# Fused three-layer graph attention and expert feed-forward kernel in raw Bass: five hand-synchronised engine programs looping over pairs of batch items

A Trainium2 kernel in raw Bass, reviewed for correctness before it was run.

## The reference

~~~python
import numpy as np
import jax
import jax.numpy as jnp
def _softmax(x, axis=-1):
    return jax.nn.softmax(x, axis=axis)
def _gelu(x):
    return jax.nn.gelu(x, approximate=True)
def _silu(x):
    return jax.nn.silu(x)
def _sigmoid(x):
    return jax.nn.sigmoid(x)
def _layernorm(x, axis=-1, eps=1e-05):
    m = jnp.mean(x, axis=axis, keepdims=True)
    v = jnp.var(x, axis=axis, keepdims=True)
    return (x - m) / jnp.sqrt(v + eps)
def _scatter_add(tgt, idx, src, axis=0):
    return tgt.at[idx].add(src)
def _segment_sum(src, seg, n):
    return jax.ops.segment_sum(src, seg, n)
kernel_name = 'mk_adj_ffn_d1_adj_r2_69e2d6'
def setup_inputs(seed: int=0):
    np.random.seed(seed)
    _w = jnp.asarray
    def _rec_inputs():
        import jax
        import jax.numpy as jnp
        _gk = jax.random.key(seed)
        x = -0.0002928 + 1 * jax.random.normal(jax.random.fold_in(_gk, 1), (8, 1024, 256), jnp.float32)
        _a = jax.random.bernoulli(jax.random.fold_in(_gk, 2), 0.00195312, (8, 1024, 1024))
        adj = _a.astype(jnp.int32)
        return (x, adj)
    x, adj = _rec_inputs()
    def _L0_gnn_setup():
        import jax, jax.numpy as jnp
        import numpy as np
        L = 3
        D = 256
        B, N = (8, 512)
        EPS = 1e-05
        def layernorm(x, gamma, beta):
            mu = jnp.mean(x, axis=-1, keepdims=True)
            var = jnp.var(x, axis=-1, keepdims=True)
            return (x - mu) * jax.lax.rsqrt(var + EPS) * gamma + beta
        key = jax.random.key(seed)
        ks = jax.random.split(key, 12)
        s = 1.0 / np.sqrt(D)
        node_features = jax.random.normal(ks[0], (B, N, D), dtype=jnp.float32)
        adjacency_matrix = jax.random.randint(ks[1], (B, N, N), 0, 2, dtype=jnp.int32)
        return {'node_features': node_features, 'adjacency_matrix': adjacency_matrix, 'attn_w': jax.random.normal(ks[2], (L, 2 * D), dtype=jnp.float32) * (1.0 / np.sqrt(2 * D)), 'attn_b': jax.random.normal(ks[3], (L,), dtype=jnp.float32) * 0.01, 'W1': jax.random.normal(ks[4], (L, D, 4 * D), dtype=jnp.float32) * s, 'b1': jnp.zeros((L, 4 * D), dtype=jnp.float32), 'W2': jax.random.normal(ks[5], (L, 4 * D, D), dtype=jnp.float32) * (1.0 / np.sqrt(4 * D)), 'b2': jnp.zeros((L, D), dtype=jnp.float32), 'g1': jnp.ones((L, D), dtype=jnp.float32), 'beta1': jnp.zeros((L, D), dtype=jnp.float32), 'g2': jnp.ones((L, D), dtype=jnp.float32), 'beta2': jnp.zeros((L, D), dtype=jnp.float32)}
    _L0_gnn_all = _L0_gnn_setup()
    _L0_gnn_in = {k: v for k, v in _L0_gnn_all.items() if k in ('attn_w', 'attn_b', 'W1', 'b1', 'W2', 'b2', 'g1', 'beta1', 'g2', 'beta2')}
    del _L0_gnn_all
    def _L0_ffn_setup():
        import jax, jax.numpy as jnp
        import numpy as np
        MICRO_BATCHES = 2
        TOP_K = 2
        D = 256
        E = 8
        B, S = (8, 4096)
        key = jax.random.key(seed)
        ks = jax.random.split(key, 12)
        s = 0.02
        return {'x': jax.random.normal(ks[0], (B, S, D), dtype=jnp.float32), 'ln_g': jnp.ones((D,), jnp.float32), 'ln_b': jnp.zeros((D,), jnp.float32), 'attn_w': jax.random.normal(ks[1], (D, D), jnp.float32) * s, 'attn_b': jnp.zeros((D,), jnp.float32), 'gate_w': jax.random.normal(ks[2], (E, D), jnp.float32) * s, 'fc1_w': jax.random.normal(ks[3], (E, 4 * D, D), jnp.float32) * s, 'fc1_b': jnp.zeros((E, 4 * D), jnp.float32), 'fc2_w': jax.random.normal(ks[4], (E, D, 4 * D), jnp.float32) * s, 'fc2_b': jnp.zeros((E, D), jnp.float32), 'next_w': jax.random.normal(ks[5], (D, D), jnp.float32) * s, 'next_b': jnp.zeros((D,), jnp.float32)}
    _L0_ffn_all = _L0_ffn_setup()
    _L0_ffn_in = {k: v for k, v in _L0_ffn_all.items() if k in ('ln_g', 'ln_b', 'attn_w', 'attn_b', 'gate_w', 'fc1_w', 'fc1_b', 'fc2_w', 'fc2_b', 'next_w', 'next_b')}
    del _L0_ffn_all
    return {'x': x, 'adj': adj, 'L0_gnn_attn_w': _L0_gnn_in['attn_w'], 'L0_gnn_attn_b': _L0_gnn_in['attn_b'], 'L0_gnn_W1': _L0_gnn_in['W1'], 'L0_gnn_b1': _L0_gnn_in['b1'], 'L0_gnn_W2': _L0_gnn_in['W2'], 'L0_gnn_b2': _L0_gnn_in['b2'], 'L0_gnn_g1': _L0_gnn_in['g1'], 'L0_gnn_beta1': _L0_gnn_in['beta1'], 'L0_gnn_g2': _L0_gnn_in['g2'], 'L0_gnn_beta2': _L0_gnn_in['beta2'], 'L0_ffn_ln_g': _L0_ffn_in['ln_g'], 'L0_ffn_ln_b': _L0_ffn_in['ln_b'], 'L0_ffn_attn_w': _L0_ffn_in['attn_w'], 'L0_ffn_attn_b': _L0_ffn_in['attn_b'], 'L0_ffn_gate_w': _L0_ffn_in['gate_w'], 'L0_ffn_fc1_w': _L0_ffn_in['fc1_w'], 'L0_ffn_fc1_b': _L0_ffn_in['fc1_b'], 'L0_ffn_fc2_w': _L0_ffn_in['fc2_w'], 'L0_ffn_fc2_b': _L0_ffn_in['fc2_b'], 'L0_ffn_next_w': _L0_ffn_in['next_w'], 'L0_ffn_next_b': _L0_ffn_in['next_b']}
def reference(x, adj, L0_gnn_attn_w, L0_gnn_attn_b, L0_gnn_W1, L0_gnn_b1, L0_gnn_W2, L0_gnn_b2, L0_gnn_g1, L0_gnn_beta1, L0_gnn_g2, L0_gnn_beta2, L0_ffn_ln_g, L0_ffn_ln_b, L0_ffn_attn_w, L0_ffn_attn_b, L0_ffn_gate_w, L0_ffn_fc1_w, L0_ffn_fc1_b, L0_ffn_fc2_w, L0_ffn_fc2_b, L0_ffn_next_w, L0_ffn_next_b):
    import jax
    import jax.numpy as jnp
    def _L0_gnn_ref(node_features, adjacency_matrix, attn_w, attn_b, W1, b1, W2, b2, g1, beta1, g2, beta2):
        import jax, jax.numpy as jnp
        import numpy as np
        L = 3
        D = 256
        B, N = (8, 512)
        EPS = 1e-05
        def layernorm(x, gamma, beta):
            mu = jnp.mean(x, axis=-1, keepdims=True)
            var = jnp.var(x, axis=-1, keepdims=True)
            return (x - mu) * jax.lax.rsqrt(var + EPS) * gamma + beta
        n = adjacency_matrix.shape[-1]
        mask = adjacency_matrix.astype(jnp.float32) + jnp.eye(n, dtype=jnp.float32) > 0
        x = node_features
        d = x.shape[-1]
        for l in range(attn_w.shape[0]):
            si = x @ attn_w[l, :d]
            sj = x @ attn_w[l, d:]
            scores = si[:, :, None] + sj[:, None, :] + attn_b[l]
            scores = jnp.where(scores >= 0, scores, 0.2 * scores)
            scores = jnp.where(mask, scores, -jnp.inf)
            attn = jax.nn.softmax(scores, axis=-1)
            agg = jnp.einsum('bij,bjd->bid', attn, x)
            h = layernorm(x + agg, g1[l], beta1[l])
            ff = jax.nn.gelu(h @ W1[l] + b1[l], approximate=False) @ W2[l] + b2[l]
            x = layernorm(h + ff, g2[l], beta2[l])
        return x
    def _L0_ffn_ref(x, ln_g, ln_b, attn_w, attn_b, gate_w, fc1_w, fc1_b, fc2_w, fc2_b, next_w, next_b):
        import jax, jax.numpy as jnp
        import numpy as np
        MICRO_BATCHES = 2
        TOP_K = 2
        D = 256
        E = 8
        B, S = (8, 4096)
        b, s, d = x.shape
        xf = x.reshape(b * s, d)
        mu = jnp.mean(xf, axis=-1, keepdims=True)
        var = jnp.var(xf, axis=-1, keepdims=True)
        normed = (xf - mu) / jnp.sqrt(var + 1e-05) * ln_g + ln_b
        x_attn = normed @ attn_w.T + attn_b + xf
        logits = x_attn @ gate_w.T
        _scores, _indices = jax.lax.top_k(logits, TOP_K)
        e = fc1_w.shape[0]
        t = b * s // (MICRO_BATCHES * e)
        tok = x_attn.reshape(MICRO_BATCHES, e, t, d)
        h = jnp.einsum('meti,ehi->meth', tok, fc1_w) + fc1_b[None, :, None, :]
        h = jax.nn.gelu(h, approximate=False)
        y = jnp.einsum('meth,edh->metd', h, fc2_w) + fc2_b[None, :, None, :]
        yf = y.reshape(b * s, d)
        out = jax.nn.gelu(yf @ next_w.T + next_b, approximate=False)
        return out.reshape(b, s, d)
    x = x + _L0_gnn_ref(_layernorm(x, axis=-1), adj, L0_gnn_attn_w, L0_gnn_attn_b, L0_gnn_W1, L0_gnn_b1, L0_gnn_W2, L0_gnn_b2, L0_gnn_g1, L0_gnn_beta1, L0_gnn_g2, L0_gnn_beta2)
    x = x + _L0_ffn_ref(_layernorm(x, axis=-1), L0_ffn_ln_g, L0_ffn_ln_b, L0_ffn_attn_w, L0_ffn_attn_b, L0_ffn_gate_w, L0_ffn_fc1_w, L0_ffn_fc1_b, L0_ffn_fc2_w, L0_ffn_fc2_b, L0_ffn_next_w, L0_ffn_next_b)
    return x
_drawn_inputs = setup_inputs
def setup_inputs(seed=0):
    import zlib
    import numpy as np
    out = dict(_drawn_inputs(seed))
    spreads = {'L0_gnn_b1': (0.0, 0.1),
     'L0_gnn_b2': (0.0, 0.1),
     'L0_gnn_g1': (1.0, 0.2),
     'L0_gnn_beta1': (0.0, 0.1),
     'L0_gnn_g2': (1.0, 0.2),
     'L0_gnn_beta2': (0.0, 0.1),
     'L0_ffn_ln_g': (1.0, 0.6),
     'L0_ffn_ln_b': (0.0, 0.8),
     'L0_ffn_attn_b': (0.0, 0.8),
     'L0_ffn_fc1_b': (0.0, 0.8),
     'L0_ffn_fc2_b': (0.0, 0.8),
     'L0_ffn_next_b': (0.0, 0.8)}
    factors = {'L0_gnn_attn_b': 64.0,
     'L0_ffn_attn_w': 8.0,
     'L0_ffn_fc1_w': 4.951,
     'L0_ffn_fc2_w': 4.646,
     'L0_ffn_next_w': 3.646}
    for name, (base, spread) in spreads.items():
        noise = np.random.default_rng([zlib.crc32(name.encode()), seed]).standard_normal(out[name].shape)
        drawn = base * np.exp(spread * noise) if base else spread * noise
        out[name] = jnp.asarray(drawn.astype(out[name].dtype))
    for name, factor in factors.items():
        out[name] = (out[name] * factor).astype(out[name].dtype)
    return out
~~~

## The kernel

A first version; none has passed the check yet.

The kernel runs the whole reference in one launch. Four trips each take two batch items through three GNN layers, then through the layernorm, expert FFN and output projection. Softmax is factored as the larger of two exponentials, from PE-broadcast columns G and H with sj and 0.2·sj as activation bias. The masked row maximum comes from a multiply-max over adjacency rows, and a ones column in X supplies the denominator. Units of 512 rows are software-pipelined over PE, ACT, DVE, Pool and SP with counting semaphores, and GNN and expert weights rotate through three slots.

~~~python
from contextlib import ExitStack
import concourse.bass as bass
from concourse import mybir
P = 128
F32 = mybir.dt.float32
BF16 = mybir.dt.bfloat16
I32 = mybir.dt.int32
U8 = mybir.dt.uint8
ALU = mybir.AluOpType
ACT = mybir.ActivationFunctionType
AX = mybir.AxisListType
def adj_ffn_kernel(nc, x, adj, adj_t, attn_rows, attn_b, w1, b1, w2, rows, ffn_cols, attn_w, fc1, fc2, expert_cols,
                   next_w, next_b, eye, out):
    B, _, NT, D = x.shape
    N = NT * P
    L = w1.shape[0]
    KD = D // P
    HID = w1.shape[3]
    KH = HID // P
    PAIRS = B // 2
    UR = 4
    U = UR * P
    HALVES = NT // UR
    EPS = 1e-5
    SLOPE = 0.2
    GNN = L * 2 * HALVES
    FFN = 2 * HALVES
    UNITS = GNN + FFN
    PREPS = L * 2
    S_TILES = N // U
    WORK = PREPS * S_TILES + GNN * (KD + KH) + FFN * (2 * KD + KH)
    AGG = GNN * UR + FFN * (KD + UR)
    HIDS = UNITS * KH
    PT = GNN * NT
    ADJS = PREPS * NT
    WORK_BUFS, AGG_BUFS, HID_BUFS, ADJ_BUFS = 2, 2, 4, 2
    W_SLOTS = 3
    STAGES = L + HALVES
    def unit(g):
        return g // (2 * HALVES), g // HALVES % 2, g % HALVES
    S_AT = KH // 2
    def prep_after(g):
        l, b, half = unit(g)
        if half == 0 and b == 1 and l + 1 < L:
            return 2 * (l + 1)
        if half == 0 and b == 0 and l > 0:
            return 2 * l + 1
        return None
    s_tile_end, hT_end, front_end = {0: S_TILES, 1: 2 * S_TILES}, {}, {}
    tiles = 2 * S_TILES
    for g in range(GNN):
        hT_end[g] = tiles + KD
        if prep_after(g) is not None:
            s_tile_end[prep_after(g)] = tiles + KD + S_AT + 2 + S_TILES
            tiles += S_TILES
        tiles += KD + KH
    for f in range(FFN):
        if f == 0:
            tiles += 2 * KD
        front_end[f] = tiles
        tiles += KH + (2 * KD if f + 1 < FFN else 0)
    assert tiles == WORK
    with ExitStack() as ctx:
        def sb(name, shape, dt=F32):
            return ctx.enter_context(nc.sbuf_tensor(name, shape, dt))
        def sem(name):
            return ctx.enter_context(nc.semaphore(name))
        X = [sb(f"X{i}", [P, NT, D + 1]) for i in range(2)]
        mask = [sb(f"mask{i}", [P, NT, N], U8) for i in range(2)]
        prob = sb("prob", [P, 2, NT, U])
        branch = sb("branch", [P, NT, U])
        hid = sb("hid", [P, HID_BUFS, U])
        w1s = sb("w1s", [P, W_SLOTS, KD, HID])
        w2s = sb("w2s", [P, W_SLOTS, KH, D])
        h = sb("h", [P, UR, D])
        e = sb("e", [P, 2, UR, D])
        hT = sb("hT", [P, KD, U])
        s_row = sb("s_row", [P, N])
        adj_rows = sb("adj_rows", [P, ADJ_BUFS, N], I32)
        junk = sb("junk", [P, N], BF16)
        row_s = sb("row_s", [P, L, 5, D])
        attn_row = sb("attn_row", [P, L, 2, D])
        attn_bias = sb("attn_bias", [P, L])
        b1s = sb("b1s", [P, L, KH])
        ffn_col = sb("ffn_col", [P, 3, KD])
        exp_col = sb("exp_col", [P, HALVES, KH + KD])
        attn_ws = sb("attn_ws", [P, KD, D])
        next_ws = sb("next_ws", [P, KD, D])
        next_row = sb("next_row", [P, D])
        ident = sb("ident", [P, P])
        ident8 = sb("ident8", [P, P], U8)
        si = sb("si", [P, 2, NT])
        sj = sb("sj", [P, 2, NT])
        sj2 = sb("sj2", [P, 2, NT])
        G = sb("G", [P, 2, NT])
        H = sb("H", [P, 2, NT])
        c_col = sb("c_col", [P, NT])
        m_col = sb("m_col", [P, NT])
        u_col = sb("u_col", [P, NT])
        smin = sb("smin", [P, 1])
        rden = sb("rden", [P, UR, 1])
        stats = sb("stats", [P, NT, 6])
        mv = sb("mv", [P, NT, 2])
        var_e = sb("var_e", [P, NT])
        rstd = sb("rstd", [P, NT])
        neg_half = sb("neg_half", [P, NT])
        xfT = prob[:, 0, 0:KD, :]
        nT = prob[:, 0, KD:2 * KD, :]
        yT = prob[:, 0, 2 * KD:3 * KD, :]
        x_in = branch[:, :, :].rearrange("p (f a) (b d) -> p f (a b) d", f=FFN, d=D)
        agg = [ctx.enter_context(nc.psum_tensor(f"agg{i}", [P, 512], F32)) for i in range(2)]
        ff = [ctx.enter_context(nc.psum_tensor(f"ff{i}", [P, 512], F32)) for i in range(2)]
        work = [ctx.enter_context(nc.psum_tensor(f"work{i}", [P, 512], F32)) for i in range(2)]
        g_bc = ctx.enter_context(nc.psum_tensor("g_bc", [P, 512], F32))
        h_bc = ctx.enter_context(nc.psum_tensor("h_bc", [P, 512], F32))
        consts_in = sem("consts_in")
        x_loaded = sem("x_loaded")
        xin_loaded = sem("xin_loaded")
        mask_loaded = sem("mask_loaded")
        adj_loaded = [sem(f"adj_loaded{i}") for i in range(ADJ_BUFS)]
        w_loaded = [sem(f"w_loaded{i}") for i in range(STAGES)]
        stored = sem("stored")
        work_done = sem("work_done")
        work_moved = sem("work_moved")
        agg_done = sem("agg_done")
        agg_moved = sem("agg_moved")
        hid_used = sem("hid_used")
        ff_moved = sem("ff_moved")
        bcast_done = sem("bcast_done")
        exps_done = sem("exps_done")
        prob_ready = sem("prob_ready")
        s_ready = sem("s_ready")
        cols_ready = sem("cols_ready")
        adj_used = sem("adj_used")
        h_ready = sem("h_ready")
        var_ready = sem("var_ready")
        rstd_ready = sem("rstd_ready")
        hb_ready = sem("hb_ready")
        z_ready = sem("z_ready")
        x_ready = sem("x_ready")
        front_ready = sem("front_ready")
        o_gelu = sem("o_gelu")
        y_ready = sem("y_ready")
        dve_step = sem("dve_step")
        pool_step = sem("pool_step")
        consts_set = sem("consts_set")
        block = ctx.enter_context(nc.Block())
        NORMS = 2 + GNN * (UR + 1) + FFN * 2
        @block.sync
        def _(sp):
            for dst, src in ((row_s[:], rows.partition_broadcast(P)), (attn_row[:], attn_rows.partition_broadcast(P)),
                             (attn_bias[:], attn_b.partition_broadcast(P)), (b1s[:], b1), (ffn_col[:], ffn_cols),
                             (attn_ws[:], attn_w), (next_ws[:], next_w), (next_row[:], next_b.partition_broadcast(P)),
                             (ident[:], eye)):
                sp.dma_start(dst, src).then_inc(consts_in, 16)
            with sp.Fori(0, PAIRS) as p:
                def wait(semaphore, count):
                    sp.wait_ge(semaphore, count)
                    sp.wait_ge(consts_in, 16)
                def load_w(s):
                    slot = s % W_SLOTS
                    if s >= L:
                        wait(hid_used, p * HIDS + (s - L + 1) * 2 * HALVES * KH + HID_BUFS)
                    if s < L:
                        sp.dma_start(w1s[:, slot], w1[s]).then_inc(w_loaded[s], 16)
                        sp.dma_start(w2s[:, slot], w2[s]).then_inc(w_loaded[s], 16)
                    else:
                        j = p * HALVES + (s - L)
                        sp.dma_start(w1s[:, slot:slot + 1], fc1[bass.ds(j, 1)].rearrange("e p k n -> p e k n")).then_inc(w_loaded[s], 16)
                        sp.dma_start(w2s[:, slot:slot + 1], fc2[bass.ds(j, 1)].rearrange("e p k n -> p e k n")).then_inc(w_loaded[s], 16)
                        sp.dma_start(exp_col[:, s - L:s - L + 1], expert_cols[bass.ds(j, 1)].rearrange("e p n -> p e n")).then_inc(w_loaded[s], 16)
                def load_adj(k):
                    b = k % 2
                    for t in range(NT):
                        n = k * NT + t
                        wait(adj_used, p * ADJS + n + 1)
                        sp.dma_start(adj_rows[:, n % ADJ_BUFS:n % ADJ_BUFS + 1],
                                     adj[bass.ds(p + b * PAIRS, 1), t * P:(t + 1) * P, :].rearrange("o p n -> p o n"))\
                            .then_inc(adj_loaded[n % ADJ_BUFS], 16)
                for b in range(2):
                    sp.dma_start(X[b][:, :, 0:D], x[bass.ds(p + b * PAIRS, 1)].rearrange("o p t d -> p (o t) d"))\
                        .then_inc(x_loaded, 16)
                load_w(0)
                load_adj(0)
                load_adj(1)
                load_w(1)
                load_w(2)
                load_adj(2)
                load_adj(3)
                load_w(3)
                load_adj(4)
                load_adj(5)
                load_w(4)
                wait(prob_ready, p * PT + PT)
                for f in range(FFN):
                    b, half = f % 2, f // 2
                    sp.dma_start(x_in[:, f], x[bass.ds(p + b * PAIRS, 1), :, half * UR:(half + 1) * UR, :]
                                 .rearrange("o p t d -> p (o t) d")).then_inc(xin_loaded, 16)
                for f in range(FFN):
                    b, half = f % 2, f // 2
                    wait(y_ready, p * FFN * UR + (f + 1) * UR)
                    sp.dma_start(out[bass.ds(p + b * PAIRS, 1), :, half * UR:(half + 1) * UR, :]
                                 .rearrange("o p t d -> p (o t) d"), e[:, 1]).then_inc(stored, 16)
                wait(stored, p * FFN * 16 + FFN * 16)
        @block.gpsimd
        def _(pool):
            pool.memset(neg_half[:], -0.5).then_inc(consts_set, 1)
            pool.wait_ge(consts_set, 1)
            pool.dma_start(ident8[:], eye).then_inc(consts_in, 16)
            pool.wait_ge(consts_in, 160)
            with pool.Fori(0, PAIRS) as p:
                pool.sem_clear(pool_step)
                steps = [0]
                norms = [0]
                for b in range(2):
                    pool.dma_start(mask[b][:], adj_t[bass.ds(p + b * PAIRS, 1)].rearrange("o p t n -> p (o t) n"))\
                        .then_inc(mask_loaded, 16)
                def step(ins):
                    steps[0] += 1
                    ins.then_inc(pool_step, 1)
                    return steps[0]
                def power(a, b):
                    pool.wait_ge(var_ready, p * NORMS + norms[0] + 1)
                    pool.wait_ge(consts_set, 1)
                    n = step(pool.tensor_scalar(var_e[:, a:b], mv[:, a:b, 1], EPS, 1.0, ALU.add, ALU.mult))
                    pool.wait_ge(pool_step, n)
                    pool.tensor_tensor(rstd[:, a:b], var_e[:, a:b], neg_half[:, a:b], ALU.pow).then_inc(rstd_ready, 1)
                    norms[0] += 1
                def first_power(g):
                    for r in range(UR):
                        power(r, r + 1)
                def add_b2(g):
                    for r in range(UR):
                        pool.wait_ge(h_ready, p * GNN * UR + g * UR + r + 1)
                        pool.tensor_tensor(e[:, g % 2, r], h[:, r], row_s[:, unit(g)[0], 0], ALU.add).then_inc(hb_ready, 1)
                def affine(g):
                    l, b, half = unit(g)
                    for r in range(UR):
                        pool.wait_ge(z_ready, p * GNN * UR + g * UR + r + 1)
                        n = step(pool.tensor_tensor(e[:, g % 2, r], e[:, g % 2, r], row_s[:, l, 3], ALU.mult))
                        pool.wait_ge(pool_step, n)
                        pool.tensor_tensor(X[b][:, half * UR + r, 0:D], e[:, g % 2, r], row_s[:, l, 4], ALU.add)\
                            .then_inc(x_ready, 1)
                power(0, NT)
                power(0, NT)
                for g in range(GNN):
                    if g >= 1:
                        power(UR, 2 * UR)
                    first_power(g)
                    add_b2(g)
                    if g >= 1:
                        affine(g - 1)
                power(0, UR)
                power(0, UR)
                power(UR, 2 * UR)
                affine(GNN - 1)
                for f in range(FFN):
                    if f + 1 < FFN:
                        power(0, UR)
                        power(0, UR)
                    b, half = f % 2, f // 2
                    for r in range(UR):
                        pool.wait_ge(o_gelu, p * FFN * UR + f * UR + r + 1)
                        pool.tensor_tensor(e[:, 1, r], e[:, 1, r], X[b][:, half * UR + r, 0:D], ALU.add).then_inc(y_ready, 1)
        @block.vector
        def _(dve):
            for b in range(2):
                dve.memset(X[b][:, :, D:D + 1], 1.0).then_inc(consts_set, 1)
            dve.sem_inc(agg_moved, AGG_BUFS)
            dve.sem_inc(ff_moved, 1)
            dve.sem_inc(adj_used, ADJ_BUFS)
            dve.wait_ge(consts_in, 160)
            dve.wait_ge(consts_set, 3)
            with dve.Fori(0, PAIRS) as p:
                dve.sem_clear(dve_step)
                steps = [0]
                norms = [0]
                aggs = [0]
                def step(ins):
                    steps[0] += 1
                    ins.then_inc(dve_step, 1)
                    return steps[0]
                def need(n):
                    dve.wait_ge(dve_step, n)
                def ask_rstd(tiles):
                    ns = [step(dve.bn_stats(stats[:, t, :], src)) for t, src in tiles]
                    for (t, _), n in zip(tiles, ns):
                        need(n)
                        ins = dve.bn_aggr(mv[:, t, :], stats[:, t, :])
                    ins.then_inc(var_ready, 1)
                    norms[0] += 1
                    return norms[0]
                def normalise(dst, src, t):
                    return dve.tensor_scalar(dst, src, mv[:, t, 0:1], rstd[:, t:t + 1], ALU.subtract, ALU.mult)
                def dots(l, b, t, before):
                    if before is not None:
                        need(before)
                    for which, col in ((0, si), (1, sj)):
                        n = step(dve.tensor_tensor_reduce(junk[:, which * D:(which + 1) * D], X[b][:, t, 0:D], attn_row[:, l, which],
                                                          1.0, 0.0, ALU.mult, ALU.add, col[:, b, t:t + 1]))
                    return n
                def prepare(k):
                    l, b = k // 2, k % 2
                    dve.wait_ge(work_moved, p * WORK + s_tile_end[k] + WORK_BUFS)
                    need(step(dve.tensor_reduce(smin[:], s_row[:], AX.X, ALU.min)))
                    shifted = step(dve.tensor_scalar(s_row[:], s_row[:], smin[:], 1.0, ALU.subtract, ALU.add))
                    for t in range(NT):
                        n = k * NT + t
                        dve.wait_ge(adj_loaded[n % ADJ_BUFS], (p * ADJS + n - n % ADJ_BUFS) * (16 // ADJ_BUFS) + 16)
                        need(shifted)
                        dve.tensor_tensor_reduce(junk[:], adj_rows[:, n % ADJ_BUFS], s_row[:], 1.0, 0.0, ALU.mult, ALU.max,
                                                 u_col[:, t:t + 1]).then_inc(adj_used, 1)
                        dve.wait_ge(adj_used, p * ADJS + n + 1 + ADJ_BUFS)
                    need(step(dve.tensor_scalar(u_col[:], u_col[:], -1.0, smin[:], ALU.add, ALU.add)))
                    need(step(dve.tensor_tensor(u_col[:], u_col[:], sj[:, b], ALU.max)))
                    need(step(dve.tensor_scalar(c_col[:], si[:, b], attn_bias[:, l:l + 1], None, ALU.add)))
                    need(step(dve.tensor_tensor(u_col[:], u_col[:], c_col[:], ALU.add)))
                    need(step(dve.scalar_tensor_tensor(m_col[:], u_col[:], SLOPE, u_col[:], ALU.mult, ALU.max)))
                    step(dve.tensor_tensor(G[:, b], c_col[:], m_col[:], ALU.subtract))
                    step(dve.tensor_scalar(sj2[:, b], sj[:, b], SLOPE, None, ALU.mult))
                    dve.scalar_tensor_tensor(H[:, b], c_col[:], SLOPE, m_col[:], ALU.mult, ALU.subtract).then_inc(cols_ready, 1)
                def probabilities(g):
                    l, b, half = unit(g)
                    for t in range(NT):
                        dve.wait_ge(exps_done, p * PT + g * NT + t + 1)
                        need(step(dve.tensor_tensor(prob[:, g % 2, t], prob[:, g % 2, t], branch[:, t], ALU.max)))
                        dve.tensor_tensor(prob[:, g % 2, t], prob[:, g % 2, t], mask[b][:, t, half * U:(half + 1) * U], ALU.min)\
                            .then_inc(prob_ready, 1)
                def first_norm(g):
                    l, b, half = unit(g)
                    for r in range(UR):
                        bank = agg[aggs[0] % AGG_BUFS]
                        dve.wait_ge(agg_done, p * AGG + aggs[0] + 1)
                        need(step(dve.reciprocal(rden[:, r], bank[:, D:D + 1])))
                        dve.scalar_tensor_tensor(h[:, r], bank[:, 0:D], rden[:, r], X[b][:, half * UR + r, 0:D], ALU.mult, ALU.add)\
                            .then_inc(agg_moved, 1)
                        aggs[0] += 1
                        dve.wait_ge(agg_moved, p * AGG + aggs[0] + AGG_BUFS)
                        asked = ask_rstd([(r, h[:, r])])
                        dve.wait_ge(rstd_ready, p * NORMS + asked)
                        need(step(normalise(h[:, r], h[:, r], r)))
                        need(step(dve.tensor_tensor(h[:, r], h[:, r], row_s[:, l, 1], ALU.mult)))
                        dve.tensor_tensor(h[:, r], h[:, r], row_s[:, l, 2], ALU.add).then_inc(h_ready, 1)
                def second_sums(g):
                    dve.wait_ge(hid_used, p * HIDS + (g + 1) * KH + HID_BUFS)
                    dve.wait_ge(hb_ready, p * GNN * UR + (g + 1) * UR)
                    for r in range(UR):
                        ins = dve.tensor_tensor(e[:, g % 2, r], ff[r // 2][:, r % 2 * D:(r % 2 + 1) * D], e[:, g % 2, r], ALU.add)
                        if r < UR - 1:
                            step(ins)
                    ins.then_inc(ff_moved, 1)
                    dve.wait_ge(ff_moved, p * UNITS + g + 2)
                    return ask_rstd([(UR + r, e[:, g % 2, r]) for r in range(UR)])
                def second_norm(g, asked):
                    l, b, half = unit(g)
                    dve.wait_ge(rstd_ready, p * NORMS + asked)
                    for r in range(UR):
                        normalise(e[:, g % 2, r], e[:, g % 2, r], UR + r).then_inc(z_ready, 1)
                    if l + 1 < L:
                        n = None
                        for r in range(UR):
                            dve.wait_ge(x_ready, p * GNN * UR + g * UR + r + 1)
                            n = dots(l + 1, b, half * UR + r, n)
                        if half == HALVES - 1:
                            need(n)
                            dve.tensor_scalar(sj2[:, b], sj[:, b], SLOPE, None, ALU.mult).then_inc(s_ready, 1)
                            dve.wait_ge(s_ready, p * PREPS + (l + 1) * 2 + b + 1)
                def front(f):
                    b, half = f % 2, f // 2
                    a = half * UR
                    l_unit = GNN - 2 * HALVES + b * HALVES + half
                    dve.wait_ge(x_ready, p * GNN * UR + max(l_unit + 1, GNN - 1) * UR)
                    dve.wait_ge(xin_loaded, p * FFN * 16 + FFN * 16)
                    need(step(dve.tensor_tensor(X[b][:, a:a + UR, 0:D], X[b][:, a:a + UR, 0:D], x_in[:, f], ALU.add)))
                    asked = ask_rstd([(r, X[b][:, a + r, 0:D]) for r in range(UR)])
                    dve.wait_ge(rstd_ready, p * NORMS + asked)
                    for r in range(UR):
                        n = step(normalise(h[:, r], X[b][:, a + r, 0:D], r))
                    need(n)
                    asked = ask_rstd([(r, h[:, r]) for r in range(UR)])
                    dve.wait_ge(rstd_ready, p * NORMS + asked)
                    for r in range(UR):
                        ins = normalise(e[:, 0, r], h[:, r], r)
                        if r < UR - 1:
                            step(ins)
                    ins.then_inc(front_ready, 1)
                dve.wait_ge(x_loaded, p * 32 + 32)
                for b in range(2):
                    asked = ask_rstd([(t, X[b][:, t, 0:D]) for t in range(NT)])
                    dve.wait_ge(rstd_ready, p * NORMS + asked)
                    for t in range(NT):
                        n = step(normalise(X[b][:, t, 0:D], X[b][:, t, 0:D], t))
                    need(n)
                    for t in range(NT):
                        n = dots(0, b, t, n)
                    need(n)
                    dve.tensor_scalar(sj2[:, b], sj[:, b], SLOPE, None, ALU.mult).then_inc(s_ready, 1)
                    dve.wait_ge(s_ready, p * PREPS + b + 1)
                dve.wait_ge(mask_loaded, p * 32 + 32)
                for b in range(2):
                    for t in range(NT):
                        own = mask[b][:, t, t * P:(t + 1) * P]
                        n = step(dve.tensor_tensor(own, own, ident8[:], ALU.add))
                need(n)
                prepare(0)
                prepare(1)
                probabilities(0)
                for g in range(GNN):
                    l, b, half = unit(g)
                    if g >= 1:
                        asked = second_sums(g - 1)
                    first_norm(g)
                    if g >= 1:
                        second_norm(g - 1, asked)
                    k = prep_after(g)
                    if k is not None:
                        prepare(k)
                    if g + 1 < GNN:
                        probabilities(g + 1)
                dve.wait_ge(work_done, p * WORK + hT_end[GNN - 1])
                dve.wait_ge(hb_ready, p * GNN * UR + GNN * UR)
                front(0)
                asked = second_sums(GNN - 1)
                second_norm(GNN - 1, asked)
                for f in range(FFN):
                    for d in range(KD):
                        dve.wait_ge(agg_done, p * AGG + aggs[0] + 1)
                        dve.wait_ge(work_moved, p * WORK + front_end[f] + WORK_BUFS)
                        dve.scalar_tensor_tensor(xfT[:, d], agg[aggs[0] % AGG_BUFS][:, 0:U], ffn_col[:, 2, d:d + 1], xfT[:, d],
                                                 ALU.add, ALU.add).then_inc(agg_moved, 1)
                        aggs[0] += 1
                    if f + 1 < FFN:
                        front(f + 1)
                    dve.wait_ge(hid_used, p * HIDS + (GNN + f + 1) * KH + HID_BUFS)
                    for d in range(KD):
                        ins = dve.tensor_scalar(yT[:, d], ff[d][:, 0:U], exp_col[:, f // 2, KH + d:KH + d + 1], None, ALU.add)
                        if d < KD - 1:
                            step(ins)
                    ins.then_inc(ff_moved, 1)
                    for r in range(UR):
                        dve.wait_ge(agg_done, p * AGG + aggs[0] + 1)
                        if r == 0 and f > 0:
                            dve.wait_ge(stored, p * FFN * 16 + f * 16)
                        dve.tensor_tensor(e[:, 1, r], agg[aggs[0] % AGG_BUFS][:, 0:D], next_row[:], ALU.add).then_inc(agg_moved, 1)
                        aggs[0] += 1
                dve.wait_ge(dve_step, steps[0])
        @block.scalar
        def _(act):
            act.sem_inc(work_moved, WORK_BUFS)
            act.wait_ge(consts_in, 160)
            with act.Fori(0, PAIRS) as p:
                works = [0]
                def branches(g):
                    l, b, half = unit(g)
                    act.wait_ge(bcast_done, p * GNN + g + 1)
                    if g >= 2:
                        act.wait_ge(agg_done, p * AGG + (g - 1) * UR)
                    for t in range(NT):
                        act.activation(prob[:, g % 2, t], g_bc[:, 0:U], ACT.Exp, bias=sj[:, b, t:t + 1])
                        if g >= 1:
                            act.wait_ge(prob_ready, p * PT + (g - 1) * NT + t + 1)
                        act.activation(branch[:, t], h_bc[:, 0:U], ACT.Exp, bias=sj2[:, b, t:t + 1]).then_inc(exps_done, 1)
                def move(dst, **how):
                    n = works[0]
                    act.wait_ge(work_done, p * WORK + n + 1)
                    act.activation(dst, work[n % WORK_BUFS][:, 0:U], **how).then_inc(work_moved, 1)
                    works[0] += 1
                def hidden(u, k, bias):
                    act.wait_ge(hid_used, p * HIDS + u * KH + k + 1)
                    move(hid[:, k % HID_BUFS], func=ACT.Gelu, bias=bias)
                def s_rows(k):
                    for t in range(S_TILES):
                        move(s_row[:, t * U:(t + 1) * U], func=ACT.Copy)
                s_rows(0)
                act.wait_ge(cols_ready, p * PREPS + 1)
                s_rows(1)
                branches(0)
                for g in range(GNN):
                    l, b, half = unit(g)
                    if g + 1 < GNN:
                        branches(g + 1)
                    for d in range(KD):
                        move(hT[:, d], func=ACT.Copy)
                    for k in range(KH):
                        hidden(g, k, b1s[:, l, k:k + 1])
                        if k == S_AT + 1 and prep_after(g) is not None:
                            act.wait_ge(cols_ready, p * PREPS + prep_after(g))
                            s_rows(prep_after(g))
                def front(f):
                    for d in range(KD):
                        move(xfT[:, d], func=ACT.Copy)
                    for d in range(KD):
                        move(nT[:, d], func=ACT.Identity, scale=ffn_col[:, 0, d:d + 1], bias=ffn_col[:, 1, d:d + 1])
                front(0)
                aggs = GNN * UR
                for f in range(FFN):
                    for k in range(KH):
                        hidden(GNN + f, k, exp_col[:, f // 2, k:k + 1])
                    if f + 1 < FFN:
                        front(f + 1)
                    aggs += KD
                    for r in range(UR):
                        aggs += 1
                        act.wait_ge(agg_moved, p * AGG + aggs + AGG_BUFS)
                        act.activation(e[:, 1, r], e[:, 1, r], ACT.Gelu).then_inc(o_gelu, 1)
        @block.tensor
        def _(pe):
            pe.sem_inc(hid_used, HID_BUFS)
            pe.wait_ge(consts_in, 160)
            with pe.Fori(0, PAIRS) as p:
                works = [0]
                aggs = [0]
                def work_bank():
                    pe.wait_ge(work_moved, p * WORK + works[0] + 1)
                    works[0] += 1
                    return work[(works[0] - 1) % WORK_BUFS]
                def agg_bank():
                    pe.wait_ge(agg_moved, p * AGG + aggs[0] + 1)
                    aggs[0] += 1
                    return agg[(aggs[0] - 1) % AGG_BUFS]
                def s_rows(k):
                    b = k % 2
                    pe.wait_ge(s_ready, p * PREPS + k + 1)
                    for i in range(S_TILES):
                        bank = work_bank()
                        for t in range(UR):
                            col = sj[:, b, i * UR + t:i * UR + t + 1]
                            ins = pe.transpose(bank[:, t * P:(t + 1) * P], col.to_broadcast([P, P]), ident[:])
                        ins.then_inc(work_done, 1)
                def broadcast(g):
                    l, b, half = unit(g)
                    pe.wait_ge(cols_ready, p * PREPS + l * 2 + b + 1)
                    if g >= 1:
                        pe.wait_ge(exps_done, p * PT + g * NT)
                    for bank, col in ((g_bc, G), (h_bc, H)):
                        for t in range(UR):
                            c = half * UR + t
                            ins = pe.transpose(bank[:, t * P:(t + 1) * P], col[:, b, c:c + 1].to_broadcast([P, P]), ident[:])
                    ins.then_inc(bcast_done, 1)
                def aggregate(g):
                    l, b, half = unit(g)
                    for r in range(UR):
                        bank = agg_bank()
                        for t in range(NT):
                            if r == 0:
                                pe.wait_ge(prob_ready, p * PT + g * NT + t + 1)
                            ins = pe.matmul(bank[:, 0:D + 1], prob[:, g % 2, t, r * P:(r + 1) * P], X[b][:, t, :],
                                            start=(t == 0), stop=(t == NT - 1))
                        ins.then_inc(agg_done, 1)
                def turn(src, ready):
                    for d in range(KD):
                        bank = work_bank()
                        for r in range(UR):
                            if d == 0:
                                ready(r)
                            ins = pe.transpose(bank[:, r * P:(r + 1) * P], src[:, r, d * P:(d + 1) * P], ident[:])
                        ins.then_inc(work_done, 1)
                def feed_forward(u, slot, hin, second, between):
                    base = [0] * KH
                    def first(k):
                        bank = work_bank()
                        base[k] = works[0]
                        for d in range(KD):
                            ins = pe.matmul(bank[:, 0:U], w1s[:, slot, d, k * P:(k + 1) * P], hin[:, d], start=(d == 0), stop=(d == KD - 1))
                        ins.then_inc(work_done, 1)
                    def other(k):
                        if k == 0:
                            pe.wait_ge(ff_moved, p * UNITS + u + 1)
                        pe.wait_ge(work_moved, p * WORK + base[k] + WORK_BUFS)
                        second(k).then_inc(hid_used, 1)
                    first(0)
                    for k in range(1, KH):
                        first(k)
                        between(k - 1)
                        other(k - 1)
                    between(KH - 1)
                    other(KH - 1)
                s_rows(0)
                s_rows(1)
                broadcast(0)
                for g in range(GNN):
                    l, b, half = unit(g)
                    if g + 1 < GNN:
                        broadcast(g + 1)
                    aggregate(g)
                    turn(h, lambda r: pe.wait_ge(h_ready, p * GNN * UR + g * UR + r + 1))
                    if g % (2 * HALVES) == 0:
                        pe.wait_ge(w_loaded[l], p * 32 + 32)
                    pe.wait_ge(work_moved, p * WORK + works[0] + WORK_BUFS)
                    def second(k):
                        for r in range(UR):
                            ins = pe.matmul(ff[r // 2][:, r % 2 * D:(r % 2 + 1) * D], hid[:, k % HID_BUFS, r * P:(r + 1) * P],
                                            w2s[:, l % W_SLOTS, k], start=(k == 0 and r % 2 == 0), stop=(k == KH - 1),
                                            skip_group_check=True)
                        return ins
                    def between(k):
                        if k == S_AT and prep_after(g) is not None:
                            s_rows(prep_after(g))
                    feed_forward(g, l % W_SLOTS, hT, second, between)
                def front(f):
                    turn(h, lambda r: pe.wait_ge(front_ready, p * FFN + f + 1))
                    turn(e[:, 0], lambda r: None)
                front(0)
                for f in range(FFN):
                    stage = L + f // 2
                    if f % 2 == 0:
                        pe.wait_ge(w_loaded[stage], p * 48 + 48)
                    pe.wait_ge(work_moved, p * WORK + works[0] + WORK_BUFS)
                    for d in range(KD):
                        bank = agg_bank()
                        for c in range(KD):
                            ins = pe.matmul(bank[:, 0:U], attn_ws[:, c, d * P:(d + 1) * P], nT[:, c], start=(c == 0), stop=(c == KD - 1))
                        ins.then_inc(agg_done, 1)
                    pe.wait_ge(agg_moved, p * AGG + aggs[0] + AGG_BUFS)
                    def second(k):
                        for d in range(KD):
                            ins = pe.matmul(ff[d][:, 0:U], w2s[:, stage % W_SLOTS, k, d * P:(d + 1) * P], hid[:, k % HID_BUFS],
                                            start=(k == 0), stop=(k == KH - 1))
                        return ins
                    feed_forward(GNN + f, stage % W_SLOTS, xfT, second, lambda k: None)
                    if f + 1 < FFN:
                        front(f + 1)
                    pe.wait_ge(ff_moved, p * UNITS + GNN + f + 2)
                    for r in range(UR):
                        bank = agg_bank()
                        for c in range(KD):
                            ins = pe.matmul(bank[:, 0:D], yT[:, c, r * P:(r + 1) * P], next_ws[:, c], start=(c == 0), stop=(c == KD - 1))
                        ins.then_inc(agg_done, 1)
def kernel(**inputs):
    import numpy as np
    import concourse.bacc as bacc
    from concourse.bass_utils import run_bass_kernel_spmd
    a = {k: np.asarray(v) for k, v in inputs.items()}
    B, N, D = a["x"].shape
    L, E = a["L0_gnn_W1"].shape[0], a["L0_ffn_fc1_w"].shape[0]
    HID = a["L0_gnn_W1"].shape[2]
    def tiled(w):
        return np.moveaxis(w.reshape(*w.shape[:-2], w.shape[-2] // P, P, w.shape[-1]), -2, -3)
    def columns(v):
        return np.swapaxes(v.reshape(*v.shape[:-1], v.shape[-1] // P, P), -1, -2)
    arrays = {
        "x": tiled(a["x"]),
        "adj": a["adj"],
        "adj_t": tiled(np.swapaxes(a["adj"], 1, 2)),
        "attn_rows": a["L0_gnn_attn_w"].reshape(L, 2, D),
        "attn_b": a["L0_gnn_attn_b"],
        "w1": tiled(a["L0_gnn_W1"]),
        "b1": np.moveaxis(columns(a["L0_gnn_b1"]), 0, 1),
        "w2": tiled(a["L0_gnn_W2"]),
        "rows": np.stack([a[f"L0_gnn_{n}"] for n in ("b2", "g1", "beta1", "g2", "beta2")], 1),
        "ffn_cols": np.moveaxis(columns(np.stack([a[f"L0_ffn_{n}"] for n in ("ln_g", "ln_b", "attn_b")])), 0, 1),
        "attn_w": tiled(a["L0_ffn_attn_w"].T),
        "fc1": tiled(np.swapaxes(a["L0_ffn_fc1_w"], 1, 2)),
        "fc2": tiled(np.swapaxes(a["L0_ffn_fc2_w"], 1, 2)),
        "expert_cols": np.concatenate([columns(a["L0_ffn_fc1_b"]), columns(a["L0_ffn_fc2_b"])], 2),
        "next_w": tiled(a["L0_ffn_next_w"].T),
        "next_b": a["L0_ffn_next_b"],
        "eye": np.eye(P, dtype=np.float32),
    }
    arrays = {k: np.ascontiguousarray(v) for k, v in arrays.items()}
    nc = bacc.Bacc("TRN2", target_bir_lowering=False, num_devices=1)
    args = [nc.dram_tensor(f"in_{k}", v.shape, mybir.dt.from_np(v.dtype), kind="ExternalInput").ap() for k, v in arrays.items()]
    out = nc.dram_tensor("out", arrays["x"].shape, F32, kind="ExternalOutput").ap()
    adj_ffn_kernel(nc, *args, out)
    r = run_bass_kernel_spmd(nc, [{f"in_{k}": v for k, v in arrays.items()}], core_ids=[0])
    return np.moveaxis(r.results[0]["out"], 1, 2).reshape(B, N, D)
~~~

## The check

The check is the build for the chip, then a run in the instruction-level simulator with its race detector on. The run must end, and the outputs must be finite and agree with the reference within bounds. The ways it can end:

A. it passes
B. a data race: two accesses to the same memory (SBUF, PSUM or DRAM) that nothing orders, a PSUM bank conflict among them
C. a semaphore race: a wait that different increments can meet, or an increment or clear that is not ordered with a wait and can change what the wait sees
D. deadlock or hang: instructions wait on each other for ever, whether the build finds the cycle, the simulator stops, or the run times out
E. NaN or inf turns up in an output or on the way
F. wrong values: finite, but they differ from the reference by more than the check allows
G. a read of memory that was never written or still holds another tile's data, or an access out of bounds
H. the build refuses the kernel: no space, an operand or instruction that the hardware rules do not allow, or a check of the builder such as low-precision accumulation
I. the chip stops the program with an error

## The review, before the run

**Space.** SBUF comes to about 198,300 bytes per partition, under the roughly 208 KiB usable. The eight PSUM tensors fill the eight banks exactly.

**Tile counts.** Per trip WORK = 12 + 120 + 48 = 180, AGG = 72, HIDS = 128 and NORMS = 70.
- Pool's `power` calls sum to 2+11+48+3+6 = 70, in DVE's ask order.
- PE puts the `s_rows` tiles after `first(5)`. ACT moves them after `hidden(5)`, and `s_tile_end` uses `KD + S_AT + 2 + S_TILES`, so all three agree.
- `adj_loaded` for tile n reaches (p·48+n−n%2)·8+16, one DMA in flight per semaphore. Safe.

**Buffer reuse.**
- `prob[:, g % 2]`: ACT waits `agg_done` to (g−1)·UR. Safe.
- `branch` as `x_in`: SP waits for all of `prob_ready`. The next trip's ACT writes follow DVE through `cols_ready` and `bcast_done`. Safe.
- X overwritten by `affine(g-1)`: it follows `add_b2(g)`, so every aggregate of unit g is finished. Safe.
- `e[:, 1]` at f=0: no direct x_ready wait covers unit 11. However, `front(1)` waits an rstd that Pool produces after `affine(GNN - 1)`. Safe.
- Weight slots: stages 3 and 4 wait `hid_used` at 36 and 68 per trip. Trip starts follow the final `stored` wait. Safe.
- `junk`: the first `dots` of a unit passes `None`, but later `need` calls already cover the old writes. Safe.
- `sem_clear` of `dve_step` and `pool_step`: each follows a wait for every increment of the previous trip. Safe.

**PSUM.** The GNN `ff` banks hold two groups. `start=(k == 0 and r % 2 == 0)` clears the bank once, so the other half overwrites on its first matmul. Work, agg and broadcast banks are handed over by semaphores.

**Deadlock.** Unit g's PE `s_rows` needs DVE's `second_norm(g-1)`, which needs nothing later from PE. `prepare` then needs ACT moves already in order and SP's adjacency loads (`adj_loaded`). `front(0)` needs `x_ready` 44, which Pool supplies in loop 11. No cycle found.

**Layouts and numerics.** Expert index p·2+half matches the reference's reshape. The diagonal mask may be 2, which is harmless because the probabilities do not exceed 1 beyond rounding. Empty rows fall back to own sj. `junk` is bf16, but the accumulator outputs are fp32. A builder objection there is possible.

**Semaphore identity, the weak area.** Most semaphores have one incrementing engine, or are waited at the full sum of their DMAs. Two are not.

`consts_set` gets one increment from `pool.memset(neg_half[:], -0.5).then_inc(consts_set, 1)` and two from DVE's memsets of X, with nothing ordering the engines. `dve.wait_ge(consts_set, 3)` takes the full sum and is sound. `pool.wait_ge(consts_set, 1)` at the top of Pool's program is met by whichever of the three lands first. It therefore does not prove that Pool's memset finished. The later pow is still ordered, since `var_ready` comes from a DVE that saw 3, so values survive. The wait itself remains ambiguous.

`consts_in` gets ten DMAs of 16, nine from SP and one from Pool. Four engines wait 160, the full sum. SP's helper adds `sp.wait_ge(consts_in, 16)`. For adjacency tiles 0 and 1, `adj_used` is already met by `dve.sem_inc(adj_used, ADJ_BUFS)`, issued before DVE waits for the constants. SP therefore reaches the 16-wait with all ten DMAs possibly in flight. The Trainium skill's page "DMA: Bandwidth & Descriptors" warns that DMAs sharing a semaphore let a partial count be filled by another's completions.

No data depends on either wait. A detector that judges semaphores by unordered increments would still stop on them in the first trip. The least trust goes to the top-level `pool.wait_ge(consts_set, 1)`, then to the 16-wait.

Chances: A 25%, B 7%, C 50%, D 3%, E 1%, F 4%, G 2%, H 7%, I 1%.

Forecast: C.

## The result

The version failed with a semaphore race.

~~~text
SemaphoreRace: Pool (I-480) waits for semaphore $135 consts_set >= 1, which can be met by Pool (I-478) (incremented it to 1) and also by DVE (I-1452) (incremented it to 2), DVE (I-1453) (incremented it to 3): on hardware the wait may pass after either.
~~~

## The repair

A later version passed the same check. Against the failing version:

~~~diff
--- before.py
+++ after.py
@@ -104,6 +104,7 @@
         var_e = sb("var_e", [P, NT])
         rstd = sb("rstd", [P, NT])
         neg_half = sb("neg_half", [P, NT])
+        eps_row = sb("eps_row", [P, NT])
         xfT = prob[:, 0, 0:KD, :]
         nT = prob[:, 0, KD:2 * KD, :]
         yT = prob[:, 0, 2 * KD:3 * KD, :]
@@ -114,6 +115,7 @@
         g_bc = ctx.enter_context(nc.psum_tensor("g_bc", [P, 512], F32))
         h_bc = ctx.enter_context(nc.psum_tensor("h_bc", [P, 512], F32))
         consts_in = sem("consts_in")
+        ident8_in = sem("ident8_in")
         x_loaded = sem("x_loaded")
         xin_loaded = sem("xin_loaded")
         mask_loaded = sem("mask_loaded")
@@ -143,7 +145,8 @@
         y_ready = sem("y_ready")
         dve_step = sem("dve_step")
         pool_step = sem("pool_step")
-        consts_set = sem("consts_set")
+        norm_consts = sem("norm_consts")
+        ones_set = sem("ones_set")
         block = ctx.enter_context(nc.Block())
         NORMS = 2 + GNN * (UR + 1) + FFN * 2
         @block.sync
@@ -153,14 +156,12 @@
                              (attn_ws[:], attn_w), (next_ws[:], next_w), (next_row[:], next_b.partition_broadcast(P)),
                              (ident[:], eye)):
                 sp.dma_start(dst, src).then_inc(consts_in, 16)
+            sp.sem_inc(stored, 16)
             with sp.Fori(0, PAIRS) as p:
-                def wait(semaphore, count):
-                    sp.wait_ge(semaphore, count)
-                    sp.wait_ge(consts_in, 16)
                 def load_w(s):
                     slot = s % W_SLOTS
                     if s >= L:
-                        wait(hid_used, p * HIDS + (s - L + 1) * 2 * HALVES * KH + HID_BUFS)
+                        sp.wait_ge(hid_used, p * HIDS + (s - L + 1) * 2 * HALVES * KH + HID_BUFS)
                     if s < L:
                         sp.dma_start(w1s[:, slot], w1[s]).then_inc(w_loaded[s], 16)
                         sp.dma_start(w2s[:, slot], w2[s]).then_inc(w_loaded[s], 16)
@@ -173,10 +174,11 @@
                     b = k % 2
                     for t in range(NT):
                         n = k * NT + t
-                        wait(adj_used, p * ADJS + n + 1)
+                        sp.wait_ge(adj_used, p * ADJS + n + 1)
                         sp.dma_start(adj_rows[:, n % ADJ_BUFS:n % ADJ_BUFS + 1],
                                      adj[bass.ds(p + b * PAIRS, 1), t * P:(t + 1) * P, :].rearrange("o p n -> p o n"))\
                             .then_inc(adj_loaded[n % ADJ_BUFS], 16)
+                sp.wait_ge(stored, p * FFN * 16 + 16)
                 for b in range(2):
                     sp.dma_start(X[b][:, :, 0:D], x[bass.ds(p + b * PAIRS, 1)].rearrange("o p t d -> p (o t) d"))\
                         .then_inc(x_loaded, 16)
@@ -191,23 +193,24 @@
                 load_adj(4)
                 load_adj(5)
                 load_w(4)
-                wait(prob_ready, p * PT + PT)
+                sp.wait_ge(prob_ready, p * PT + PT)
                 for f in range(FFN):
                     b, half = f % 2, f // 2
                     sp.dma_start(x_in[:, f], x[bass.ds(p + b * PAIRS, 1), :, half * UR:(half + 1) * UR, :]
                                  .rearrange("o p t d -> p (o t) d")).then_inc(xin_loaded, 16)
                 for f in range(FFN):
                     b, half = f % 2, f // 2
-                    wait(y_ready, p * FFN * UR + (f + 1) * UR)
+                    sp.wait_ge(y_ready, p * FFN * UR + (f + 1) * UR)
                     sp.dma_start(out[bass.ds(p + b * PAIRS, 1), :, half * UR:(half + 1) * UR, :]
                                  .rearrange("o p t d -> p (o t) d"), e[:, 1]).then_inc(stored, 16)
-                wait(stored, p * FFN * 16 + FFN * 16)
+            sp.wait_ge(stored, PAIRS * FFN * 16 + 16)
         @block.gpsimd
         def _(pool):
-            pool.memset(neg_half[:], -0.5).then_inc(consts_set, 1)
-            pool.wait_ge(consts_set, 1)
-            pool.dma_start(ident8[:], eye).then_inc(consts_in, 16)
-            pool.wait_ge(consts_in, 160)
+            pool.memset(neg_half[:], -0.5).then_inc(norm_consts, 1)
+            pool.memset(eps_row[:], EPS).then_inc(norm_consts, 1)
+            pool.wait_ge(norm_consts, 2)
+            pool.dma_start(ident8[:], eye).then_inc(ident8_in, 16)
+            pool.wait_ge(consts_in, 144)
             with pool.Fori(0, PAIRS) as p:
                 pool.sem_clear(pool_step)
                 steps = [0]
@@ -221,8 +224,7 @@
                     return steps[0]
                 def power(a, b):
                     pool.wait_ge(var_ready, p * NORMS + norms[0] + 1)
-                    pool.wait_ge(consts_set, 1)
-                    n = step(pool.tensor_scalar(var_e[:, a:b], mv[:, a:b, 1], EPS, 1.0, ALU.add, ALU.mult))
+                    n = step(pool.tensor_tensor(var_e[:, a:b], mv[:, a:b, 1], eps_row[:, a:b], ALU.add))
                     pool.wait_ge(pool_step, n)
                     pool.tensor_tensor(rstd[:, a:b], var_e[:, a:b], neg_half[:, a:b], ALU.pow).then_inc(rstd_ready, 1)
                     norms[0] += 1
@@ -265,12 +267,13 @@
         @block.vector
         def _(dve):
             for b in range(2):
-                dve.memset(X[b][:, :, D:D + 1], 1.0).then_inc(consts_set, 1)
+                dve.memset(X[b][:, :, D:D + 1], 1.0).then_inc(ones_set, 1)
             dve.sem_inc(agg_moved, AGG_BUFS)
             dve.sem_inc(ff_moved, 1)
             dve.sem_inc(adj_used, ADJ_BUFS)
-            dve.wait_ge(consts_in, 160)
-            dve.wait_ge(consts_set, 3)
+            dve.wait_ge(consts_in, 144)
+            dve.wait_ge(ident8_in, 16)
+            dve.wait_ge(ones_set, 2)
             with dve.Fori(0, PAIRS) as p:
                 dve.sem_clear(dve_step)
                 steps = [0]
@@ -303,14 +306,15 @@
                     l, b = k // 2, k % 2
                     dve.wait_ge(work_moved, p * WORK + s_tile_end[k] + WORK_BUFS)
                     need(step(dve.tensor_reduce(smin[:], s_row[:], AX.X, ALU.min)))
-                    shifted = step(dve.tensor_scalar(s_row[:], s_row[:], smin[:], 1.0, ALU.subtract, ALU.add))
+                    step(dve.tensor_scalar(s_row[:], s_row[:], smin[:], 1.0, ALU.subtract, ALU.add))
                     for t in range(NT):
                         n = k * NT + t
+                        dve.wait_ge(adj_used, p * ADJS + n + ADJ_BUFS)
                         dve.wait_ge(adj_loaded[n % ADJ_BUFS], (p * ADJS + n - n % ADJ_BUFS) * (16 // ADJ_BUFS) + 16)
-                        need(shifted)
+                        need(step(dve.memset(u_col[:, t:t + 1], 0.0)))
                         dve.tensor_tensor_reduce(junk[:], adj_rows[:, n % ADJ_BUFS], s_row[:], 1.0, 0.0, ALU.mult, ALU.max,
                                                  u_col[:, t:t + 1]).then_inc(adj_used, 1)
-                        dve.wait_ge(adj_used, p * ADJS + n + 1 + ADJ_BUFS)
+                    dve.wait_ge(adj_used, p * ADJS + (k + 1) * NT + ADJ_BUFS)
                     need(step(dve.tensor_scalar(u_col[:], u_col[:], -1.0, smin[:], ALU.add, ALU.add)))
                     need(step(dve.tensor_tensor(u_col[:], u_col[:], sj[:, b], ALU.max)))
                     need(step(dve.tensor_scalar(c_col[:], si[:, b], attn_bias[:, l:l + 1], None, ALU.add)))
@@ -440,14 +444,14 @@
                     for r in range(UR):
                         dve.wait_ge(agg_done, p * AGG + aggs[0] + 1)
                         if r == 0 and f > 0:
-                            dve.wait_ge(stored, p * FFN * 16 + f * 16)
+                            dve.wait_ge(stored, p * FFN * 16 + f * 16 + 16)
                         dve.tensor_tensor(e[:, 1, r], agg[aggs[0] % AGG_BUFS][:, 0:D], next_row[:], ALU.add).then_inc(agg_moved, 1)
                         aggs[0] += 1
                 dve.wait_ge(dve_step, steps[0])
         @block.scalar
         def _(act):
             act.sem_inc(work_moved, WORK_BUFS)
-            act.wait_ge(consts_in, 160)
+            act.wait_ge(consts_in, 144)
             with act.Fori(0, PAIRS) as p:
                 works = [0]
                 def branches(g):
@@ -506,7 +510,7 @@
         @block.tensor
         def _(pe):
             pe.sem_inc(hid_used, HID_BUFS)
-            pe.wait_ge(consts_in, 160)
+            pe.wait_ge(consts_in, 144)
             with pe.Fori(0, PAIRS) as p:
                 works = [0]
                 aggs = [0]
~~~

## Which parts matter

Each of these was run through the same check:

- only the part of the repair at lines 107 to 117 (from `xfT = prob[:, 0, 0:KD, :]`) of the failing version: failed with a semaphore race, as before
- only the part of the repair at lines 176 to 194 (from `wait(adj_used, p * ADJS + n + 1)`) of the failing version: failed with a semaphore race, as before
- only the part of the repair at lines 443 to 509 (from `dve.wait_ge(stored, p * FFN * 16 + f * 16)`) of the failing version: failed with a semaphore race, as before
- the repair without its part at lines 443 to 509 (from `dve.wait_ge(stored, p * FFN * 16 + f * 16)`) of the failing version: deadlocked ("DeadlockException: Deadlock detected! / simulate(): machine quiescent with 9 timeline(s) still parked — deadlock: /   core 0 I-1505: parked on SemWait { wait: SyncWait { sync_type: semaphore, id: 114, ant_name: Some("work_moved"), wait_mode: sem_ge_reg, wait_value: None, wait_reg: Some("DVE_tmp_1502") }, receive_overhead_ns: 7 }")

## Why

`consts_set` has three increments from two engines. Pool issues `pool.memset(neg_half[:], -0.5).then_inc(consts_set, 1)`. DVE issues `dve.memset(X[b][:, :, D:D + 1], 1.0).then_inc(consts_set, 1)` twice, for b = 0 and 1. Nothing orders the two engines at that point.

Pool then runs `pool.wait_ge(consts_set, 1)`, meant to show that its own memset has finished. A count of 1 is reached by whichever of the three increments lands first, so the wait does not identify one event.

The tool message gives this arithmetic. In the run Pool's I-478 brought the semaphore to 1, and DVE's I-1452 and I-1453 brought it to 2 and 3. Had a DVE memset landed first, Pool's I-480 would have passed on that instead. I-480 lies so close to I-478 that it is most likely the wait before Pool's loop, not the identical one inside `power`. The message does not name the source line.

`dve.wait_ge(consts_set, 3)` is not ambiguous. It needs the sum of all three increments.

The repair removes the fault by giving each engine its own semaphore:
- Pool's constants count on `norm_consts`, with `pool.wait_ge(norm_consts, 2)` covering both of its memsets.
- DVE's ones columns count on `ones_set`, with `dve.wait_ge(ones_set, 2)`.
- The wait inside `power` is dropped, because the wait before the loop already covers `neg_half`.

This is a cure. Each wait now asks for the full sum of one engine's increments, so only one state satisfies it.

A second group of lines treats a similar pattern on `consts_in`. Ten DMAs counted there, and SP's helper waited with `sp.wait_ge(consts_in, 16)`, which any one of them could meet. The repair deletes the helper, moves Pool's DMA to `ident8_in`, and lowers the other waits from 160 to 144, the sum of SP's nine. The message shown does not name `consts_in`. Whether the checker would have objected there next was not run.

The runs of parts fit this. Lines 107 to 117 add only declarations. Lines 176 to 194 change SP's waits. Lines 443 to 509 change a `stored` count and two `consts_in` counts. None touches `consts_set`, and each alone failed with a semaphore race as before.

Leaving out only lines 443 to 509 gave a deadlock. There ACT keeps `act.wait_ge(consts_in, 160)` before its loop, and PE keeps its own 160 likewise, while the semaphore ends at 144. ACT's `s_rows(0)` moves come after that wait in its program. DVE is the waiter reported, on `work_moved`; its first such wait is in `prepare(0)` and needs 0 + 2 + 2 = 4, with only the 2 from `act.sem_inc(work_moved, WORK_BUFS)` present. Those lines are thus needed to match the new count, not to remove the reported race.

Other changes have no visible link to the message: `eps_row` with `tensor_tensor` in place of `tensor_scalar`, the memset of `u_col` before each reduction, the moved `adj_used` waits, and the offset of 16 on `stored`. Whether any of them answered a further failure is not settled. No run isolates the split of `consts_set`, so its role rests on the message and the code. That split alone was not run.

## On a chip

At this wait the code keeps the values ordered: the DMA after Pool's wait reads `eye`, not `neg_half`, and the first pow follows `var_ready`, which DVE raises only after `dve.wait_ge(consts_set, 3)`. The early pass itself could happen on hardware, as the tool says; that it does no harm here rests on the code, and no chip run is shown.

## The review in hindsight

The review was right, in both letter and place. The deciding step was to list who increments each semaphore and compare the wait with the full sum. That separated `dve.wait_ge(consts_set, 3)` (sound) from `pool.wait_ge(consts_set, 1)`, "met by whichever of the three lands first". It also kept apart two questions, whether the data is ordered and whether the wait is ambiguous, and so did not let the safe data argue the wait away.

One small flaw. It says a detector would stop on both waits "in the first trip", but the top-level Pool wait stands before `pool.Fori` and runs once, outside any trip. It does not mention the second `pool.wait_ge(consts_set, 1)`, inside `power`, but that one follows a wait on `var_ready`, which DVE raises after seeing 3, so all three increments are ordered before it.

Its further suspicion, the 16-wait on `consts_in`, was removed by the repair, but no run shows that the checker objected to it.

## What to carry to other kernels

For every semaphore, list all engines and DMAs that increment it, and check that each wait asks for a count only one set of increments can reach. A small count on a semaphore that another engine also increments, with nothing ordering that increment, does not prove that the engine's own work is done, and here the checker refused it although other waits order the data. To make a wait unambiguous, give each producer its own semaphore, or wait for the full sum; a partial count over several DMAs in flight is ambiguous even with one issuer. When an increment is moved off a shared semaphore, lower every wait on the old sum at once, and add a wait on the new semaphore wherever the moved work's data is used and no other wait already orders it: here two waits left at 160 against 144 went with a deadlock.
